# A change to a kernel

A Trainium2 kernel in raw Bass for eight cores. Each change is traced through the code before it is run; then its result is given, and at the end why.

## The inputs

From the reference program:

~~~python
kernel_name = 'mk_perceiver_d1_seqx_r2_5f099f'
~~~

The reference program's inputs, by name, type and shape, before any split over the cores:

~~~text
x: float32 [32, 64, 512]
ctx_512: float32 [32, 512, 256]
L0_xattn_Wq: float32 [512, 512]
L0_xattn_bq: float32 [512]
L0_xattn_Wk: float32 [256, 512]
L0_xattn_bk: float32 [512]
L0_xattn_Wv: float32 [256, 512]
L0_xattn_bv: float32 [512]
L0_attn_Wq: float32 [512, 512]
L0_attn_bq: float32 [512]
L0_attn_gq: float32 [512]
L0_attn_betaq: float32 [512]
L0_attn_Wk: float32 [512, 512]
L0_attn_bk: float32 [512]
L0_attn_gk: float32 [512]
L0_attn_betak: float32 [512]
L0_attn_Wv: float32 [512, 512]
L0_attn_bv: float32 [512]
L0_attn_gv: float32 [512]
L0_attn_betav: float32 [512]
L0_attn_Wfq: float32 [512, 512]
L0_attn_bfq: float32 [512]
L0_attn_Wfk: float32 [512, 512]
L0_attn_bfk: float32 [512]
L0_attn_ga: float32 [512]
L0_attn_ba: float32 [512]
L0_attn_W1: float32 [512, 2048]
L0_attn_b1: float32 [2048]
L0_attn_W2: float32 [2048, 512]
L0_attn_b2: float32 [512]
L0_ffn_gate_w: float32 [512, 8]
L0_ffn_experts: float32 [8, 512, 512]
~~~

## The kernel

This version passes the check below. Parts that the changes do not touch are left out, as marked.

~~~python
import concourse.bass as bass
from concourse import mybir
from contextlib import ExitStack
CORES = 8
B, NQ, D = 32, 64, 512
BC = B // CORES
NK, KD = 512, 256
H, DH = 16, 32
MLP = 2048
E, SLOTS = 8, 8
P = 128
TOK = BC * NQ
T = TOK // P
BPT = P // NQ
DC, CC, KC = D // P, KD // P, NK // P
HC = P // DH
KVW = P + HC
ROWB = BC * HC
LN_EPS, GATE_MIN, DEN_EPS = 1e-5, 1e-6, 1e-6
SINKHORN_ROUNDS = 8
BS = BPT * SLOTS
# ... lines 22 to 43 left out
PIECES = WHOLE // PARTED
# ... lines 45 to 49 left out
for _name, _width in [("ident", P), ("block_mask", KVW), ("off_batch", TOK), ("head_of_row", H), ("row_to_feature", P),
                      ("row_is_bc", BC * DC), ("same_batch", P), ("slot_code", P), ("token_id", 1), ("probe_mask", HC),
# ... lines 52 to 54 left out
CONST_WIDTH = _at
# ... lines 56 to 88 left out
def build(nc, d, out):
# ... lines 90 to 98 left out
    with ctx:
        def sb(name, shape, dt=fp32):
            return ctx.enter_context(nc.sbuf_tensor(name, shape, dt))
        def sem(name):
            return ctx.enter_context(nc.semaphore(name))
        cst = sb("cst", [P, CONST_WIDTH])
        c = {n: cst[:, a:b] for n, (a, b) in CONST_COLS.items()}
        rows = sb("rows", [P, len(ROWS), D])
# ... lines 107 to 111 left out
        res = sb("res", [P, T, D])
# ... lines 113 to 124 left out
        oT = sb("oT", [P, 2, CC, TOK], f32r)
# ... lines 126 to 130 left out
        area = sb("area", [P, 2 * BC * NK * CC])
        HALF = BC * NK * CC
        ctxs = area[:, 0:HALF].rearrange("p (b k c) -> p b k c", b=BC, k=KC)
        ctxT = area[:, HALF:2 * HALF].rearrange("p (c b k) -> p c b k", c=CC, b=BC)
        W = T * D
        at = [0]
        def place(width):
            at[0] += width
            return area[:, at[0] - width:at[0]]
        qn = place(W).rearrange("p (t f) -> p t f", t=T)
        pqT = qn.rearrange("p t f -> p (t f)").rearrange("p (c q) -> p c q", c=DC)
        kv = place(BC * DC * KVW)
        kn = kv[:, 0:W].rearrange("p (t f) -> p t f", t=T)
        kv = kv.rearrange("p (b c w) -> p b c w", b=BC, c=DC)
# ... lines 145 to 148 left out
        kept = area[:, 0:KEPT * D].rearrange("p (n f) -> p n f", n=KEPT)
        held = area[:, KEPT * D:KEPT * D + PARTED * UNIT].rearrange("p (j k f) -> p j k f", j=PARTED, k=2)
        tail_at = KEPT * D + PARTED * UNIT
        wonT = area[:, tail_at:tail_at + 2 * T * P].rearrange("p (g t r) -> p g t r", g=2, t=T)
        routedT = area[:, tail_at + 2 * T * P:tail_at + 2 * T * P + DC * T * ROUTED].rearrange("p (k r) -> p k r", k=DC)
# ... lines 154 to 156 left out
        on = place(W).rearrange("p (t f) -> p t f", t=T)
# ... lines 158 to 161 left out
        s0kv = place(BC * DC * HC).rearrange("p (b c h) -> p b c h", b=BC, c=DC)
        aT = sb("aT", [P, CC * TOK])
        o32 = aT[:, :].rearrange("p (t c) -> p t c", t=T)
        aT = aT[:, :].rearrange("p (c q) -> p c q", c=CC)
# ... lines 166 to 170 left out
        probe = sb("probe", [P, DC, BC])
# ... lines 172 to 176 left out
        s0in = sb("s0in", [P, T, BPT * DC])
# ... lines 178 to 180 left out
        RB = BPT * DH
        by_row = c["ident"][0:RB, 0:RB].rearrange("p (b r) -> p r b", b=BPT)[:, 0:R, :]
# ... lines 183 to 191 left out
        spare_T = pT[:, :, :, :].rearrange("p t k q -> p (t k q)")
        routed = (spare_T[:, 0:D], spare_T[:, D:D + WIDTH])
        def native(u):
            return (g32.rearrange("p s f q -> p (s f q)"), spare, spare_T)[U_W1.index(u)]
        def half(u, w):
            if u in BORROWED:
                return (qT, kT)[u - U_EXP][:, w].rearrange("p c q -> p (c q)")
            return ring[:, slot_of(u), w, :]
        gate_of = sb("gate_of", [P, R])
        NORMS = ["x", "x1", "q", "k", "v", "o", "y"]
        bn_all = sb("bn_all", [P, len(NORMS), T, 9])
        bn = {n: bn_all[:, i] for i, n in enumerate(NORMS)}
        mv = {n: sb("mv_" + n, [P, T, 2]) for n in NORMS}
        rstd = {n: sb("rstd_" + n, [P, T]) for n in NORMS}
        banks = ctx.enter_context(nc.psum_tensor("banks", [P, 8, 512], fp32))
        col_inv = banks[:, 1, 2 * R:3 * R]
        row_sum = banks[:, 1, 3 * R:3 * R + T]
        XT_BANKS = {"x": (2, 3), "x1": (2, 3), "o": (6, 4), "y": (6, 7)}
        XT_NTH = {"x": 0, "x1": 1, "o": 2, "y": 3}
        GATE_BANK = 0
        RAW_BANK = 1
        S0_BANKS = (5, 1)
        s0_of = [banks[:, b, 2:3] for b in S0_BANKS]
        XQ_BANKS, XK_BANKS = (0, 1, 6, 7), slice(2, 4)
        Q_BANKS, K_BANKS, V_BANKS = (0, 4), (1, 5), (6, 2)
        QT_BANKS, KT_BANKS = (7, 3), (0, 4)
        LOGIT_BANKS, FK_BANKS = QT_BANKS, K_BANKS
        FQ_BANKS = (5, 4)
        KV_PAIRS = ((0, 6), (2, 4))
        ND_PAIRS = (0, 2)
        ON_BANKS = (7, 5)
        H1_BANKS = (0, 1, 7, 5)
        EXPERT_BANKS = (4, 5, 6, 7)
        GATHER_BANKS, ROUTED_BANKS, WON_BANK = (0, 2), (3, 0), 1
        SCATTERS = [(0, 0, PIECES), (1, 0, PIECES // 2), (1, PIECES // 2, PIECES)]
        def piece(n):
            return slice(n * WIDTH, (n + 1) * WIDTH)
        def scattered(t, a, b):
            return banks[:, t * PIECES + a:t * PIECES + b, 0:WIDTH]
        def bank(k):
            return banks[:, k, :]
        def two_banks(k):
            return banks[:, k:k + 2, 0:2 * KVW].rearrange("p a (k w) -> p a k w", k=2)
        def split(ap, n):
            return ap.rearrange("p (a b) -> p a b", a=n)
        def bc(ap, n, shape):
            return ap.unsqueeze(n).broadcast_to(shape)
        def chunks(ap):
            return split(ap, 2)
        def logits_of(t):
            b = bank(LOGIT_BANKS[t])
            return b[:, 0:P], b[:, P:P + 1]
        def scores_of(t):
            b = bank(LOGIT_BANKS[t])
            return b[:, 2 * P:2 * P + H], b[:, 3 * P:3 * P + BPT * DC]
        def q_bank(f):
            return bank(XQ_BANKS[f])[:, 0:TOK]
        def tile_cols(t):
            return slice(t * P, (t + 1) * P)
# ... lines 251 to 257 stand in the diff
        lo_dve, lo_pool = sem("lo_dve"), sem("lo_pool")
        unit_mm = sem("unit_mm")
        tile0_mm = sem("tile0_mm")
        mv_ready = {n: sem("mv_ready_" + n) for n in NORMS}
        rstd_ready = {n: sem("rstd_ready_" + n) for n in NORMS}
        norm_ready = {n: sem("norm_ready_" + n) for n in NORMS}
        dve_chain, pool_chain = sem("dve_chain"), sem("pool_chain")
        zeroed, idle_ready = sem("zeroed"), sem("idle_ready")
        bias_high, bias_ready, vec_high, vec_pairs = (sem(n) for n in ("bias_high", "bias_ready", "vec_high", "vec_pairs"))
        quads_ready = sem("quads_ready")
        gs_mm, raw_mm, raw_ready, mean_ready = (sem(n) for n in ("gs_mm", "raw_mm", "raw_ready", "mean_ready"))
        xn_added, res_ready = [sem(f"xn_added{t}") for t in range(T)], sem("res_ready")
        xT_mm, xT_hi, xT_lo = sem("xT_mm"), sem("xT_hi"), sem("xT_lo")
        qT_hi, qT_lo = sem("qT_hi"), sem("qT_lo")
        aT_ready, s0_mm, s0_ready = sem("aT_ready"), sem("s0_mm"), sem("s0_ready")
        sc_mm, abias_ready, probs_ready, rl_ready = (sem(n) for n in ("sc_mm", "abias_ready", "probs_ready", "rl_ready"))
        pT_mm, pT_ready, pv_mm, o_ready = (sem(n) for n in ("pT_mm", "pT_ready", "pv_mm", "o_ready"))
        oT_mm, oT_hi, oT_lo = sem("oT_mm"), sem("oT_hi"), sem("oT_lo")
        x1_ready, x2_ready = sem("x1_ready"), sem("x2_ready")
        QT_mm, QT_hi, QT_lo = sem("QT_mm"), sem("QT_hi"), sem("QT_lo")
        KT_mm, KT_hi, KT_lo = sem("KT_mm"), sem("KT_hi"), sem("KT_lo")
        ones_set, zero_done = sem("ones_set"), sem("zero_done")
        tanh_0, tanh_q, pq_ready = sem("tanh_0"), sem("tanh_q"), sem("pq_ready")
        tanh_k, pk_ready = sem("tanh_k"), sem("pk_ready")
        pm_ready, lg_mm, lm_ready, exp_ready = sem("pm_ready"), sem("lg_mm"), sem("lm_ready"), sem("exp_ready")
        score_ready, ex_mm, a32_ready = sem("score_ready"), sem("ex_mm"), sem("a32_ready")
        kv_mm, kv_block, kv_ready, nd_mm = sem("kv_mm"), sem("kv_block"), sem("kv_ready"), sem("nd_mm")
        g_raw, g_ready = sem("g_raw"), sem("g_ready")
        gl_mm, gates_ready = sem("gl_mm"), sem("gates_ready")
        cs_mm, sink_done, gates_mm, picks_ready, picks_mm = (
            sem(n) for n in ("cs_mm", "sink_done", "gates_mm", "picks_ready", "picks_mm"))
        kept_ready, added, x3_ready, out_done = (sem(n) for n in ("kept_ready", "added", "x3_ready", "out_done"))
        in_gathered = [sem(f"in_gathered{i}") for i in range(2)]
        won_zeroed, chosen_ready, won_ready, won_mm, wonT_ready = (
            sem(n) for n in ("won_zeroed", "chosen_ready", "won_ready", "won_mm", "wonT_ready"))
        gather_mm, routedT_ready, routed_mm, routed_ready, scatter_mm = (
            sem(n) for n in ("gather_mm", "routedT_ready", "routed_mm", "routed_ready", "scatter_mm"))
        def wait_low(eng, u):
            on_pool = u in POOL_UNITS
            eng.wait_ge(lo_pool if on_pool else lo_dve, len([v for v in split_upto(u) if (v in POOL_UNITS) == on_pool]))
        def wait_high(eng, u):
            if u == U_XQ:
                eng.wait_ge(first_high, 1)
            else:
                eng.wait_ge(hi_split, len(split_upto(u)) - 1)
        def wait_unit(eng, u):
            if u in NATIVE:
                eng.wait_ge(in_native, 16 * (U_W1.index(u) + 1))
            else:
                eng.wait_ge(in_unit[in_stage(u)], 16 * (SPLIT.index(u) // STAGES + 1))
        NTH = {"x_v": 1, "q": 2, "k": 3, "v": 4, "fk": 5, "w2": 6, "experts": 7}
        LAST_UNIT = {"x_v": U_XV, "q": U_Q + 1, "k": U_K + 1, "v": U_V + 1, "fk": U_FK + 1, "w2": U_EXP - 1}
        def wait_tile(eng, n, t):
            if t == 0:
                eng.wait_ge(tile0_mm, NTH[n])
            else:
                eng.wait_ge(unit_mm, finished(LAST_UNIT[n]))
        def whole(i, j):
            if i == 0:
                return rows[:, 2 * j:2 * j + 2, :] if j < WHOLE else held[:, j - WHOLE]
            return split(stage[:, second_half(j), :], 2)
        def wait_expert(eng, e, t):
            if t == 0:
                eng.wait_ge(tile0_mm, NTH["experts"] + e)
            else:
                eng.wait_ge(unit_mm, U_EXP + 2 * (e + 1))
        def low(eng, u):
            wait_high(eng, u)
            return eng.tensor_tensor(half(u, 1), stage[:, in_stage(u), :], half(u, 0).bitcast(fp32), ALU.subtract)
        block = ctx.enter_context(nc.Block())
        @block.sync
        def _(sp):
            def unit(u):
                if u in NATIVE:
                    if u == U_W1[0]:
                        sp.wait_ge(pT_mm, T)
                        sp.wait_ge(pv_mm, T)
                    sp.dma_start(native(u), d["weights"][u]).then_inc(in_native, 16)
                else:
                    n = SPLIT.index(u)
                    if n >= STAGES:
# ... lines 339 to 352 stand in the diff
                sp.dma_start(area[:, part], d["ctx"][:, part]).then_inc(in_ctx[t], 16)
                if t == 0:
                    sp.dma_start(cst[:, P:CONST_WIDTH], d["consts"][:, P:CONST_WIDTH]).then_inc(in_const, 16)
                    sp.wait_ge(xT_mm, T)
                    for q in range(QUADS):
                        sp.dma_start(bias_raw[q * DH:q * DH + 2, :], d["bias"][q]).then_inc(in_bias, 16)
            for u in range(4, 8):
                unit(u)
            sp.dma_start(rows[:, :, :], d["rows"].partition_broadcast(P)).then_inc(in_rows, 16)
            for u in LOADED[8:]:
                unit(u)
            for t in range(T):
                sp.wait_ge(norm_ready["o"], t + 1)
            for j in range(GATHERED):
                sp.dma_start(whole(0, j), d["weights"][U_GATHERED + j].rearrange("p (k f) -> p k f", k=2))\
                    .then_inc(in_gathered[0], 16)
            for j in range(GATHERED):
                wait_low(sp, SPLIT[len(SPLIT) + j - STAGES])
                sp.dma_start(whole(1, j), d["weights"][U_GATHERED + GATHERED + j].rearrange("p (k f) -> p k f", k=2))\
                    .then_inc(in_gathered[1], 16)
            for n, (t, a, b) in enumerate(SCATTERS):
                part = slice(a * WIDTH, b * WIDTH)
                sp.wait_ge(x3_ready, n + 1)
                sp.dma_start(out[t][:, part], res[:, t, part]).then_inc(out_done, 16)
            sp.wait_ge(out_done, 16 * len(SCATTERS))
        @block.gpsimd
        def _(pool):
            count = [0]
            def edge(ins):
                ins.then_inc(pool_chain, 1)
                count[0] += 1
                return count[0]
            def rsqrt(n, t):
                pool.wait_ge(mv_ready[n], t + 1)
                pool.tensor_tensor(rstd[n][:, t:t + 1], mv[n][:, t, 1:2], minus_half[:, :], ALU.pow)\
                    .then_inc(rstd_ready[n], 1)
            done = [0]
            def lows(upto):
                for u in split_upto(upto)[done[0]:]:
                    if u in POOL_UNITS:
                        low(pool, u).then_inc(lo_pool, 1)
                done[0] = len(split_upto(upto))
            def quads():
                pool.wait_ge(in_const, 16)
                for q in range(QUADS):
                    pool.tensor_scalar(quad_of[:, q, :], c["ones"], c["block_mask"][:, P + q:P + q + 1], None, ALU.mult)\
                        .then_inc(quads_ready, 1)
            def add_norm(t):
                pool.wait_ge(norm_ready["x1"], t + 1)
                pool.tensor_tensor(res[:, t, :], res[:, t, :], xn[:, t, :], ALU.add).then_inc(xn_added[t], 1)
            v = edge(pool.memset(minus_half[:, :], -0.5))
            pool.memset(pm[:, :, :, :], 0.0).then_inc(zeroed, 1)
            pool.wait_ge(pool_chain, v)
            for t in range(T):
                rsqrt("x", t)
            lows(0)
            pool.wait_ge(vec_high, 1)
            pool.tensor_tensor(bk_pair[:, :, 1], col["x_bk"], bk_pair[:, :, 0].bitcast(fp32), ALU.subtract).then_inc(vec_pairs, 1)
            lows(3)
            quads()
            lows(4)
            rsqrt("x1", 0)
            lows(6)
            rsqrt("x1", 1)
            pool.wait_ge(pv_mm, T)
            pool.memset(sv[:, :, :, P:KVW], 1.0).then_inc(ones_set, 1)
            def residual(t):
                pool.wait_ge(norm_ready["o"], t + 1)
                pool.wait_ge(xn_added[t], 1)
                pool.tensor_tensor(res[:, t, :], res[:, t, :], on[:, t, :], ALU.add).then_inc(res_ready, 1)
            rsqrt("q", 0)
            lows(8)
            rsqrt("k", 0)
            lows(9)
            rsqrt("q", 1)
            lows(12)
            rsqrt("k", 1)
            lows(10)
            rsqrt("v", 0)
            lows(11)
            rsqrt("v", 1)
            add_norm(1)
            lows(U_W1[3])
            lows(U_W1[3] + 1)
            rsqrt("o", 0)
            lows(U_W1[3] + 3)
            rsqrt("o", 1)
            residual(0)
            residual(1)
            pool.wait_ge(unit_mm, finished(U_W1[EARLY - 1]))
            pool.memset(won, 0.0).then_inc(won_zeroed, 1)
            lows(U_EXP - 1)
            for t in range(T):
# ... lines 446 to 453 stand in the diff
                for u in upto[done[0]:]:
                    wait_unit(act, u)
                    if freed_by(u) >= 0:
                        act.wait_ge(unit_mm, finished(freed_by(u)))
                    act.copy(half(u, 0), stage[:, in_stage(u), :]).then_inc(hi_split, 1)
                done[0] = max(done[0], len(upto))
            def high_halves(dst, t, bk, mm, nth, ready):
                act.wait_ge(mm, nth)
                for i in range(2):
                    act.copy(dst[:, 0, 2 * i:2 * i + 2, tile_cols(t)], split(bank(bk), DC)[:, 2 * i:2 * i + 2, :])\
                        .then_inc(ready, 1)
            def norm_high(n, t):
                high_halves(xT, t, XT_BANKS[n][t], xT_mm, XT_NTH[n] * T + t + 1, xT_hi)
            norm_high("x", 0)
            norm_high("x", 1)
            highs(1)
            act.wait_ge(in_cols, 16)
            act.copy(bk_pair[:, :, 0], col["x_bk"]).then_inc(vec_high, 1)
            highs(2)
            for u in range(2):
                act.wait_ge(unit_mm, U_XQ + u + 1)
                for o in range(2):
                    f = 2 * u + o
                    act.activation(qT[:, 0, f, :], q_bank(f), ACT.Identity,
                                   bias=col["x_bq"][:, f:f + 1]).then_inc(qT_hi, 1)
            act.activation(phi0[:, :], col["bfk"], ACT.Tanh).then_inc(tanh_0, 1)
            act.wait_ge(unit_mm, U_XK + 1)
            act.copy(aT, banks[:, XK_BANKS, 0:TOK]).then_inc(aT_ready, 1)
            def cross_probs(t):
                act.wait_ge(abias_ready, t + 1)
                act.activation(probs[:, t, :], bank(6 + t), ACT.Exp, bias=abias[:, t:t + 1],
                               accum_out=lsum[:, t:t + 1]).then_inc(probs_ready, 1)
            def probs_copy(t):
                act.wait_ge(pT_mm, t + 1)
                act.copy(pT[:, t], split(bank(2 + t), KC)).then_inc(pT_ready, 1)
            def attended_copy(t):
                act.wait_ge(pv_mm, t + 1)
                act.wait_ge(rl_ready, t + 1)
                act.activation(o32[:, t, :], bank(t)[:, 0:KD], ACT.Copy, scale=rl[:, t:t + 1]).then_inc(o_ready, 1)
            def attended_high(t):
                act.wait_ge(oT_mm, t + 1)
                act.copy(oT[:, 0, :, tile_cols(t)], split(bank(2 + t)[:, 0:CC * P], CC)).then_inc(oT_hi, 1)
            highs(3)
            cross_probs(0)
            probs_copy(0)
            cross_probs(1)
            act.wait_ge(in_const, 16)
            act.wait_ge(in_bias, 16 * QUADS)
            for i in range(2):
                act.activation(bias[:, i * D:(i + 1) * D], bias_raw[:, i * D:(i + 1) * D], ACT.Copy, scale=c["bias_sign"])\
                    .then_inc(bias_high, 1)
            attended_copy(0)
            probs_copy(1)
            attended_high(0)
            highs(5)
            attended_copy(1)
# ... lines 510 to 516 stand in the diff
                high_halves(qT, t, QT_BANKS[t], QT_mm, t + 1, QT_hi)
            def keys_high(t):
                high_halves(kT, t, KT_BANKS[t], KT_mm, t + 1, KT_hi)
            def probe_exp(t):
                act.wait_ge(lm_ready, t + 1)
                lw, s0_exp = logits_of(t)
                act.activation(lw, lw, ACT.Exp, bias=lneg[:, t, 1:2], accum_out=lsm[:, t, 0:1])
                act.activation(s0_exp, lneg[:, t, 1:2], ACT.Exp).then_inc(exp_ready, 1)
            def key_features(t):
                wait_tile(act, "fk", t)
                act.activation(pk[:, t, :], bank(FK_BANKS[t]), ACT.Tanh).then_inc(tanh_k, 1)
            def query_features(u):
                act.wait_ge(unit_mm, finished(U_FQ + u))
                halves = chunks(bank(FQ_BANKS[u]))
                for o in range(2):
                    f = 2 * u + o
                    ins = act.activation(halves[:, o, :], halves[:, o, :], ACT.Tanh, bias=col["bfq"][:, f:f + 1])
                ins.then_inc(tanh_q, 1)
                act.wait_ge(tanh_q, u + 1)
                act.activation(pqT[:, 2 * u:2 * u + 2, :], halves, ACT.Identity, bias=1.0).then_inc(pq_ready, 1)
            def second_blocks(t):
                act.wait_ge(kv_mm, t + 1)
                for h in range(HC):
                    act.activation(kv[:, t * BPT + 1, :, h * DH:(h + 1) * DH].rearrange("p (a k) w -> p a k w", a=2),
                                   two_banks(KV_PAIRS[t][1])[:, :, :, h * DH:(h + 1) * DH], ACT.Copy,
                                   scale=c["block_mask"][:, P + h:P + h + 1]).then_inc(kv_block, 1)
            def attended_T(t):
                act.wait_ge(xn_added[t], 1)
                act.wait_ge(xT_mm, XT_NTH["o"] * T + t + 1)
                for i in range(2):
                    act.copy(raw_T[:, t, 2 * i:2 * i + 2], split(bank(XT_BANKS["o"][t]), DC)[:, 2 * i:2 * i + 2]).then_inc(a32_ready, 1)
            queries_high(0)
            highs(12)
            keys_high(0)
            highs(13)
            queries_high(1)
            highs(11)
            probe_exp(0)
            key_features(0)
            keys_high(1)
            highs(U_W1[3])
            query_features(0)
            second_blocks(0)
            probe_exp(1)
            highs(U_W1[3] + 1)
            query_features(1)
            highs(U_W1[3] + 2)
            key_features(1)
            attended_T(0)
            second_blocks(1)
            norm_high("o", 0)
            highs(U_W1[3] + 4)
            attended_T(1)
            norm_high("o", 1)
            highs(STAGES + U_FK + 1)
            for u in range(MLP_UNITS):
                act.wait_ge(unit_mm, finished(U_W1[u]))
                if u >= 2:
                    act.wait_ge(g_ready, u - 1)
                for o in range(2):
# ... lines 577 to 580 left out
                highs(splittable(U_W1[u] - (u < EARLY)))
# ... lines 582 to 585 left out
            highs(U_GATHERED - 1)
# ... lines 587 to 604 left out
        def _(dve):
# ... lines 606 to 642 left out
            def norm_low(n, t):
                low_halves(xT, t, XT_BANKS[n][t], xT_hi, XT_NTH[n] * T + t, xT_lo)
# ... lines 645 to 648 left out
            for t in range(T):
                dve.wait_ge(in_x[t], 16)
                stats("x", t, res[:, t, :])
            for t in range(T):
                norm("x", t, xn[:, t, :], res[:, t, :])
            wait_unit(dve, U_XQ)
            dve.tensor_copy(half(U_XQ, 0), stage[:, in_stage(U_XQ), :]).then_inc(first_high, 1)
            norm_low("x", 0)
            norm_low("x", 1)
# ... lines 658 to 685 left out
            def attended_low(t):
                dve.wait_ge(oT_hi, t + 1)
                dve.tensor_tensor(oT[:, 1, :, tile_cols(t)], split(bank(2 + t)[:, 0:CC * P], CC),
                                  oT[:, 0, :, tile_cols(t)].bitcast(fp32), ALU.subtract).then_inc(oT_lo, 1)
            for i in range(2):
                dve.wait_ge(bias_high, i + 1)
                part = slice(i * D, (i + 1) * D)
# ... lines 693 to 697 left out
            stats("x1", 0, bank(4))
            norm("x1", 0, xn[:, 0, :], bank(4))
            attended_low(1)
            dve.wait_ge(norm_ready["x1"], 1)
            dve.tensor_tensor(res[:, 0, :], bank(4), xn[:, 0, :], ALU.add).then_inc(xn_added[0], 1)
            norm_low("x1", 0)
            wait_tile(dve, "x_v", 1)
            dve.tensor_tensor(res[:, 1, :], bank(5), res[:, 1, :], ALU.add).then_inc(x1_ready, 1)
            dve.wait_ge(x1_ready, 1)
            stats("x1", 1, res[:, 1, :])
            norm("x1", 1, xn[:, 1, :], res[:, 1, :])
# ... lines 709 to 726 left out
            def probes(t):
                pairs = slice(t * BPT, (t + 1) * BPT)
                dve.wait_ge(QT_mm, t + 1)
                v = edge(dve.tensor_reduce(probe[:, :, pairs], bank(QT_BANKS[t]).rearrange("p (c b q) -> p c b q", c=DC, b=BPT),
# ... lines 731 to 733 left out
                dve.tensor_tensor(pm[:, t, :, t * BPT * HC:(t + 1) * BPT * HC].rearrange("p c (b h) -> p c b h", b=BPT),
                                  bc(probe[:, :, pairs], 3, [P, DC, BPT, HC]),
                                  c["probe_mask"].unsqueeze(1).unsqueeze(1).broadcast_to([P, DC, BPT, HC]), ALU.mult)\
                    .then_inc(pm_ready, 1)
            def probe_max(t):
                lw, _ = logits_of(t)
                dve.wait_ge(lg_mm, t + 1)
                after(edge(dve.tensor_tensor(lw, lw, c["off_batch"][:, tile_cols(t)], ALU.add)))
                after(edge(dve.tensor_reduce(lneg[:, t, 0:1], lw, AX, ALU.max)))
                dve.tensor_scalar(lneg[:, t, 1:2], lneg[:, t, 0:1], 0.0, -1.0, ALU.max, ALU.mult).then_inc(lm_ready, 1)
            def probe_scores(t):
                lw, s0_exp = logits_of(t)
                dve.wait_ge(exp_ready, t + 1)
                after(edge(dve.tensor_tensor(lsm[:, t, 2:3], lsm[:, t, 0:1], s0_exp, ALU.add)))
                after(edge(dve.reciprocal(lsm[:, t, 3:4], lsm[:, t, 2:3])))
                dve.tensor_scalar(lm[:, tile_cols(t)], lw, lsm[:, t, 3:4], None, ALU.mult)
                mine = slice(t * BPT * DC, (t + 1) * BPT * DC)
                dve.scalar_tensor_tensor(s0in[:, t, :], s0_exp.broadcast_to([P, BPT * DC]), lsm[:, t, 3:4],
                                         c["row_is_bc"][:, mine], ALU.mult, ALU.mult).then_inc(score_ready, 1)
            def weighted_keys(t):
                score, by_batch = scores_of(t)
                dve.wait_ge(ex_mm, t + 1)
                after(zk_done)
                s0_done = edge(dve.tensor_tensor(
                    s0kv[:, t * BPT:(t + 1) * BPT], bc(by_batch.rearrange("p (b c) -> p b c", b=BPT), 3, [P, BPT, DC, HC]),
                    zero_key[:, :, :].unsqueeze(1).broadcast_to([P, BPT, DC, HC]), ALU.mult))
                dve.wait_ge(tanh_k, t + 1)
                by_head = pk[:, t, :].rearrange("p (h e) -> p h e", h=H)
                dve.scalar_tensor_tensor(by_head, by_head, 1.0, bc(score, 2, [P, H, DH]), ALU.add, ALU.mult).then_inc(pk_ready, 1)
                return s0_done
            def blocks(t, s0_done):
                dve.wait_ge(kv_mm, t + 1)
                after(s0_done)
                for bt in range(BPT):
                    first = 0 if bt == 0 else P
                    if bt == 1:
                        dve.wait_ge(kv_block, HC * (t + 1))
                    found = two_banks(KV_PAIRS[t][bt])
                    sums = found[:, :, :, P:KVW]
                    after(edge(dve.tensor_tensor(sums, sums, s0kv[:, t * BPT + bt].rearrange("p (a k) h -> p a k h", a=2), ALU.add)))
                    dve.tensor_tensor(
                        kv[:, t * BPT + bt, :, first:KVW].rearrange("p (a k) w -> p a k w", a=2), found[:, :, :, first:KVW],
                        c["block_mask"][:, first:KVW].unsqueeze(1).unsqueeze(1).broadcast_to([P, 2, 2, KVW - first]), ALU.mult)\
                        .then_inc(kv_ready, 1)
            def products(t):
                return two_banks(ND_PAIRS[t])
            def inverses(t):
                dve.wait_ge(nd_mm, t + 1)
                after(edge(dve.tensor_scalar(den[:, t, :, :].rearrange("p (a k) h -> p a k h", a=2),
                                             products(t)[:, :, :, P:KVW], DEN_EPS, None, ALU.add)))
                return edge(dve.reciprocal(den[:, t, :, :], den[:, t, :, :]))
            def attended(t):
                after(inverses(t))
                for a in range(2):
                    v = edge(dve.tensor_tensor(
                        bank(ON_BANKS[t])[:, a * 256:(a + 1) * 256].rearrange("p (k h e) -> p k h e", k=2, h=HC),
                        products(t)[:, a, :, 0:P].rearrange("p k (h e) -> p k h e", h=HC),
                        bc(den[:, t, 2 * a:2 * a + 2, :], 3, [P, 2, HC, DH]), ALU.mult))
                after(v)
                stats("o", t, bank(ON_BANKS[t]))
            def attended_norm(t):
# ... lines 795 to 802 stand in the diff
            project("q", 1)
            queries_low(0)
            probes(0)
            queries(1)
            keys_low(0)
            project("k", 1)
            lows(13)
            keys(1)
            probe_max(0)
            queries_low(1)
            project("v", 0)
            probe_scores(0)
            keys_low(1)
            values(0)
            s0_done = weighted_keys(0)
            probes(1)
            project("v", 1)
            values(1)
            probe_max(1)
            blocks(0, s0_done)
            probe_scores(1)
            attended(0)
            s0_done = weighted_keys(1)
            attended_norm(0)
            blocks(1, s0_done)
            norm_low("o", 0)
            attended(1)
            attended_norm(1)
            norm_low("o", 1)
            lows(STAGES + U_FK + 1)
            for u in range(MLP_UNITS):
                dve.wait_ge(g_raw, u + 1)
                if u >= G_SLOTS:
                    dve.wait_ge(unit_mm, U_W2[u - G_SLOTS] + 1)
                after(edge(dve.tensor_copy(gT[:, u % G_SLOTS, 0], g32[:, u % 2])))
                dve.tensor_tensor(gT[:, u % G_SLOTS, 1], g32[:, u % 2], gT[:, u % G_SLOTS, 0].bitcast(fp32), ALU.subtract)\
                    .then_inc(g_ready, 1)
                lows(splittable(U_W1[u] - (u < EARLY)))
            def x2(t):
                wait_tile(dve, "w2", t)
                dve.wait_ge(res_ready, t + 1)
                dve.tensor_tensor(res[:, t, :], bank(2 + t), res[:, t, :], ALU.add).then_inc(x2_ready, 1)
                dve.wait_ge(x2_ready, t + 1)
                stats("y", t, res[:, t, :])
            def y_norm(t):
                norm("y", t, y[:, t, :], res[:, t, :])
            def gate_mean(t):
                dve.wait_ge(rstd_ready["y"], t + 1)
                dve.tensor_scalar(mean_part[:, t, :], gate_sum[:, :], mv["y"][:, t, 0:1], rstd["y"][:, t:t + 1], ALU.mult, ALU.mult)\
                    .then_inc(mean_ready, 1)
            def gate_values(t):
                dve.wait_ge(mean_ready, t + 1)
                dve.wait_ge(gl_mm, t + 1)
                return edge(dve.scalar_tensor_tensor(gates[:, t * E:(t + 1) * E], bank(GATE_BANK)[:, t * E:(t + 1) * E],
                                                     rstd["y"][:, t:t + 1], mean_part[:, t, :], ALU.mult, ALU.subtract))
            dve.wait_ge(gs_mm, 1)
            after(edge(dve.tensor_reduce(gate_sum[:, :], bank(GATE_BANK)[:, T * E:(T + DC) * E].rearrange("p (c e) -> p e c", c=DC),
                                         AX, ALU.add)))
            x2(0)
# ... lines 862 to 866 left out
            norm_low("y", 0)
# ... lines 868 to 872 left out
            for r in range(SINKHORN_ROUNDS):
# ... lines 874 to 880 left out
                if r == 1:
                    norm_low("y", 1)
# ... lines 883 to 887 left out
            dve.tensor_tensor(picks[0:RB].rearrange("p (r b s) -> p r b s", r=R, b=BPT),
                              top_f[0:RB].unsqueeze(1).unsqueeze(1).broadcast_to([RB, R, BPT, SLOTS]),
                              bc(by_row, 3, [RB, R, BPT, SLOTS]), ALU.mult).then_inc(picks_ready, 1)
# ... lines 891 to 912 left out
            for i, n in enumerate(ADD_ORDER):
# ... lines 914 to 922 left out
                dve.scalar_tensor_tensor(res[:, t, :], product, gate_of[:, t * E + e:t * E + e + 1], res[:, t, :],
                                         ALU.mult, ALU.add).then_inc(added, 1)
                last[t] = i + 1
            for n, (t, a, b) in enumerate(SCATTERS):
                part = split(res[:, t, a * WIDTH:b * WIDTH], b - a)
# ... lines 928 to 931 left out
        def _(pe):
# ... lines 933 to 963 left out
                pe.wait_ge(bias_ready, i // QUADS + 1)
                pe.wait_ge(quads_ready, q + 1)
                pe.matmul(out_, quad_of[:, q, :], bias[:, at:at + D], start=first, stop=False)
            def moving(u, out_, x, first=False, last=True, between=lambda k: None, ready=lambda l: None):
                wait_high(pe, u)
                for n, (w, l) in enumerate(PARTS):
                    if w == 0:
                        ready(l)
                    else:
                        wait_low(pe, u)
                    for k in range(2):
                        ins = pe.matmul(out_, x(l, k), half(u, w)[:, k * D:(k + 1) * D],
                                        start=(first and k == 0 and n == 0), stop=(last and k == 1 and n == len(PARTS) - 1))
                        between(2 * n + k)
                return ins
            def projection(u, t, bks, xT_, bias_=None, ready=lambda l, i: None, between=lambda: None, within=lambda k: None):
                if bias_ is not None:
                    add_bias(bank(bks[t]), bias_)
                for i in range(2):
                    ins = moving(u + i, bank(bks[t]), lambda l, k: xT_[:, l, 2 * i + k, tile_cols(t)], last=(i == 1),
                                 ready=lambda l: ready(l, i), between=lambda k: within(6 * i + k))
                    if t == T - 1:
                        ins.then_inc(unit_mm, 1)
                    if i == 0:
                        between()
                if t == 0:
                    ins.then_inc(tile0_mm, 1)
            def norm_transposes(n, t, bk, src, mm):
                pe.wait_ge(norm_ready[n], t + 1)
                transposes(bk, lambda k: src[:, t, k * P:(k + 1) * P], DC).then_inc(mm, 1)
            def x_transposes(n, t, src):
                norm_transposes(n, t, XT_BANKS[n][t], src, xT_mm)
            def half_ready(n, t, i, l=1):
                pe.wait_ge(xT_lo if l == 1 else xT_hi, 2 * (XT_NTH[n] * T + t) + i + 1)
            def both_ready(n):
                def ready(l, k):
                    if k % 2 == 0:
                        half_ready(n, T - 1, k // 2, l)
                return ready
            pe.wait_ge(idle_ready, 1)
            def load_up(n, bk=7):
                for _ in range(n):
                    pe.matmul(bank(bk), res[:, 0, 0:P], res[:, 0, :], start=True, stop=True)
            keep_clock(8)
            pe.wait_ge(in_x[0], 16)
            load_up(1)
            pe.wait_ge(in_ident, 16)
            pe.matmul(bank(4), ident, res[:, 0, :], start=True, stop=False)
            for t in range(T):
                x_transposes("x", t, xn)
            load_up(1)
            for u in range(2):
                stationary(U_XQ + u, [q_bank(2 * u + o) for o in range(2)], xT, both_ready("x") if u == 0 else lambda l, k: None,
                           BY_PART if u == 0 else BY_OUTPUT)
            def by_key_bias(t):
                for k in range(DC):
                    for l in range(2):
                        ins = pe.matmul(bank(S0_BANKS[t])[:, 0:2], qT[:, l, k, tile_cols(t)], bk_pair[:, k, :],
                                        start=(k == 0 and l == 0), stop=(k == DC - 1 and l == 1))
                ins.then_inc(s0_mm, 1)
# ... lines 1024 to 1032 stand in the diff
                        ins = pe.matmul(bank(6 + t)[bt * NQ:(bt + 1) * NQ, :], aT[:, k, b * NQ:(b + 1) * NQ], ctxT[:, k, b, :],
                                        start=(k == 0), stop=(k == CC - 1))
                ins.then_inc(sc_mm, 1)
            by_key_bias(1)
            def probs_transposes(t):
                pe.wait_ge(probs_ready, t + 1)
                transposes(2 + t, lambda k: probs[:, t, k * P:(k + 1) * P], KC).then_inc(pT_mm, 1)
            def probs_context(t, chunks=range(KC)):
                pe.wait_ge(in_ctx[t], 16)
                pe.wait_ge(pT_ready, t + 1)
                for k in chunks:
                    for bt in range(BPT):
                        ins = pe.matmul(bank(t)[bt * NQ:(bt + 1) * NQ, 0:KD], pT[:, t, k, bt * NQ:(bt + 1) * NQ],
                                        ctxs[:, t * BPT + bt, k, :], start=(k == 0), stop=(k == KC - 1))
                if k == KC - 1:
                    ins.then_inc(pv_mm, 1)
            def attended_transposes(t):
                pe.wait_ge(o_ready, t + 1)
                transposes(2 + t, lambda k: o32[:, t, k * P:(k + 1) * P], CC).then_inc(oT_mm, 1)
            def attended_values(t):
                moving(U_XV, bank(4 + t), lambda l, k: oT[:, l, k, tile_cols(t)],
                       ready=lambda l: pe.wait_ge((oT_hi, oT_lo)[l], t + 1))\
                    .then_inc(unit_mm if t == T - 1 else tile0_mm, 1)
            probs_transposes(0)
            probs_context(0)
            probs_transposes(1)
            add_bias(bank(4), "x_bv", first=False)
            attended_transposes(0)
            add_bias(bank(5), "x_bv")
            probs_context(1, range(KC // 2))
            attended_values(0)
            probs_context(1, range(KC // 2, KC))
            add_bias(bank(Q_BANKS[0]), "bq")
            attended_transposes(1)
            add_bias(bank(K_BANKS[0]), "bk")
            add_bias(bank(V_BANKS[0]), "bv")
            x_transposes("x1", 0, xn)
            attended_values(1)
            pe.wait_ge(xn_added[0], 1)
            add_bias(bank(Q_BANKS[1]), "bq")
            def query_transposes(t):
                norm_transposes("q", t, QT_BANKS[t], qn, QT_mm)
            def key_transposes(t):
                norm_transposes("k", t, KT_BANKS[t], kn, KT_mm)
            def probe_logits(t):
                pe.wait_ge(pm_ready, t + 1)
                pe.wait_ge(KT_lo, 2 * (t + 1))
                lw, _ = logits_of(t)
                for l in range(2):
                    for k in range(DC):
                        ins = pe.matmul(lw[k * DH:(k + 1) * DH, :], pm[:, t, k, :], kT[:, l, k, tile_cols(t)].bitcast(fp32),
                                        start=(l == 0), stop=(l == 1))
                ins.then_inc(lg_mm, 1)
            def token_scores(t):
                pe.wait_ge(score_ready, t + 1)
                score, by_batch = scores_of(t)
                pe.matmul(score, lm[:, tile_cols(t)], c["head_of_row"], start=True, stop=True)
                pe.matmul(by_batch, c["row_to_feature"], s0in[:, t, :], start=True, stop=True).then_inc(ex_mm, 1)
            def key_features(t, within=lambda k: None):
                if t == 1:
# ... lines 1093 to 1099 left out
            def keys_by_values(t):
# ... lines 1101 to 1105 left out
                for k in range(DC):
                    for bt in range(BPT):
# ... lines 1108 to 1111 left out
            def by_queries(t, u):
                pe.wait_ge(pq_ready, u + 1)
                pe.wait_ge(kv_ready, BPT * (t + 1))
                pe.wait_ge(kv_block, HC * (t + 1))
                for k in range(2 * u, 2 * u + 2):
                    for bt in range(BPT):
                        b = t * BPT + bt
# ... lines 1119 to 1134 left out
            projection(U_Q, 0, Q_BANKS, xT, ready=lambda l, i: half_ready("x1", 0, i, l))
            add_bias(bank(V_BANKS[1]), "bv")
            projection(U_K, 0, K_BANKS, xT, between=lambda: x_transposes("x1", 1, xn))
            projection(U_Q, 1, Q_BANKS, xT, ready=lambda l, i: half_ready("x1", 1, i, l))
# ... lines 1139 to 1186 left out
            def raw_transposes(t):
                pe.wait_ge(x2_ready, t + 1)
                transposes(RAW_BANK, lambda k: res[:, t, k * P:(k + 1) * P], DC).then_inc(raw_mm, 1)
# ... lines 1190 to 1209 left out
            def routing(n):
# ... lines 1211 to 1223 left out
                if n == LAST_ROUND + 6:
                    pe.wait_ge(sink_done, SINKHORN_ROUNDS)
                    for b in range(BPT):
# ... lines 1227 to 1283 left out
            def from_parted(t, pieces):
                for n in pieces:
                    mine = slice(n * P // PIECES, (n + 1) * P // PIECES)
                    ins = pe.matmul(scattered(t, n, n + 1)[:, 0, :], wonT[mine, 1, t, :], routed[1][mine, :], start=False, stop=True)
# ... lines 1288 to 1295 left out
def constants():
# ... lines 1297 to 1304 left out
    b, hd, real = rest // HC % BC, rest % HC, rest < ROWB
# ... lines 1306 to 1310 left out
    put("row_is_bc", real[:, None] & ((b * DC + chunk)[:, None] == np.arange(BC * DC)[None, :]))
# ... lines 1312 to 1319 left out
def kernel(**inputs):
# ... lines 1321 to 1345 left out
    rows = np.stack([vector(n) for n in ROWS])
# ... lines 1347 to 1349 left out
    consts = constants()
    maps = []
    for core in range(CORES):
        x = a["x"][core * BC:(core + 1) * BC].reshape(T, P, D)
        cx = a["ctx_512"][core * BC:(core + 1) * BC]
        ctx = cx.reshape(BC, KC, P, KD).transpose(2, 0, 1, 3).reshape(P, BC * NK * CC)
        ctxT = cx.reshape(BC, NK, CC, P).transpose(3, 2, 0, 1).reshape(P, BC * NK * CC)
        maps.append({"in_x": np.ascontiguousarray(x), "in_ctx": np.ascontiguousarray(ctx), "in_ctxT": np.ascontiguousarray(ctxT),
                     "in_weights": weights, "in_cols": cols, "in_rows": rows, "in_bias": bias, "in_consts": consts})
# ... lines 1359 to 1364 left out
    return np.concatenate([r["out"].reshape(BC, NQ, D) for r in results], 0)
~~~

## The check

Each version is built for the chip and then run in the instruction-level simulator with its race detector on. The run must end, and the outputs must be finite and agree with the reference within bounds. A version can fail by a data race, a semaphore race, a deadlock, NaN or inf, wrong values, a read of memory that it has not written, or a refusal by the build. The simulator fills memory that was never written with NaN and refuses most reads of bytes that still belong to an earlier tile.

## Change 1, to the kernel above

~~~diff
--- before.py
+++ after.py
@@ -251,7 +251,7 @@
         in_x = [sem(f"in_x{t}") for t in range(T)]
         in_ident, in_const, in_cols, in_rows, in_bias = (
             sem(n) for n in ("in_ident", "in_const", "in_cols", "in_rows", "in_bias"))
-        in_ctx, in_ctxT = ([sem(f"{n}{t}") for t in range(T)] for n in ("in_ctx", "in_ctxT"))
+        in_ctx, in_ctxT = [sem(f"in_ctx{t}") for t in range(T)], sem("in_ctxT")
         in_unit = [sem(f"in_unit{s}") for s in range(STAGES)]
         in_native = sem("in_native")
         first_high, hi_split = sem("first_high"), sem("hi_split")
@@ -339,14 +339,13 @@
                         wait_low(sp, SPLIT[n - STAGES])
                     sp.dma_start(stage[:, in_stage(u), :], d["weights"][u]).then_inc(in_unit[in_stage(u)], 16)
             sp.dma_start(res[:, 0, :], d["x"][0]).then_inc(in_x[0], 16)
+            sp.dma_start(res[:, 1, :], d["x"][1]).then_inc(in_x[1], 16)
+            sp.dma_start(cst[:, 0:P], d["consts"][:, 0:P]).then_inc(in_ident, 16)
             unit(0)
             unit(1)
             sp.dma_start(cols[:, :], d["cols"]).then_inc(in_cols, 16)
             unit(2)
-            for t in range(T):
-                mine = slice(t * BPT, (t + 1) * BPT)
-                sp.dma_start(ctxT[:, :, mine, :], d["ctxT"].rearrange("p (c b k) -> p c b k", c=CC, b=BC)[:, :, mine, :])\
-                    .then_inc(in_ctxT[t], 16)
+            sp.dma_start(area[:, HALF:2 * HALF], d["ctxT"]).then_inc(in_ctxT, 16)
             unit(3)
             for t in range(T):
                 part = slice(t * HALF // T, (t + 1) * HALF // T)
@@ -446,8 +445,6 @@
                 rsqrt("y", t)
         @block.scalar
         def _(act):
-            act.dma_start(res[:, 1, :], d["x"][1]).then_inc(in_x[1], 16)
-            act.dma_start(cst[:, 0:P], d["consts"][:, 0:P]).then_inc(in_ident, 16)
             done = [0]
             def highs(upto):
                 upto = split_upto(min(upto, U_GATHERED - 1))[1:]
@@ -510,7 +507,7 @@
             attended_high(1)
             highs(6)
             norm_high("x1", 0)
-            highs(8)
+            highs(7)
             norm_high("x1", 1)
             highs(9)
             def queries_high(t):
@@ -795,8 +792,8 @@
                 b = bank(ON_BANKS[t])
                 scale("o", t, on[:, t, :], b, "ba", centre("o", t, b, b, "ga"))
             project("q", 0)
+            norm_low("x1", 1)
             dve.wait_ge(in_rows, 16)
-            norm_low("x1", 1)
             queries(0)
             project("k", 0)
             keys(0)
@@ -1024,9 +1021,9 @@
             stationary(U_XK, [banks[:, XK_BANKS][:, o, 0:TOK] for o in range(2)], qT, lambda l, k: pe.wait_ge((qT_hi, qT_lo)[l], k + 1), BY_INPUT)
             pe.wait_ge(vec_pairs, 1)
             by_key_bias(0)
+            pe.wait_ge(in_ctxT, 16)
             pe.wait_ge(aT_ready, 1)
             for t in range(T):
-                pe.wait_ge(in_ctxT[t], 16)
                 for k in range(CC):
                     for bt in range(BPT):
                         b = t * BPT + bt
~~~

### Trace

1. Hunks in the diff's order.
- Semaphores: `in_ctxT` changes from a list of T = 2 to one semaphore. `in_ctx` stays a list of two.
- SP queue: the loads of `res[:, 1, :]` (`in_x[1]`) and `cst[:, 0:P]` (`in_ident`) are added after the load of `res[:, 0, :]`. The two per-tile `ctxT` loads become one load of `area[:, HALF:2 * HALF]`.
- ACT: the two DMA starts at the head of its program are removed.
- ACT: `highs(8)` before `norm_high("x1", 1)` becomes `highs(7)`. `highs(9)` still follows.
- DVE: `norm_low("x1", 1)` moves ahead of the `in_rows` wait. It touches `xT` tile 1 and bank 3.
- PE: one `pe.wait_ge(in_ctxT, 16)` before the `aT_ready` wait replaces the per-tile waits in the loop.

2. Shape and layout of the new `ctxT` load. HALF = BC * NK * CC = 4 * 512 * 2 = 4096 columns. The host builds `ctxT` as `reshape(P, BC * NK * CC)` after `transpose(3, 2, 0, 1)`, so a row is ordered (CC, BC, NK). The view is `area[:, HALF:2 * HALF].rearrange("p (c b k) -> p c b k", c=CC, b=BC)`, the same order. The old code viewed `d["ctxT"]` as `p (c b k)` and copied batches 0..1, then 2..3. One flat copy writes the same bytes at the same places. Partition is dim 0 on the SBUF side, with a contiguous row of 16 KiB, and 128 partitions stay far below the descriptor limit. The copy is legal.

3. Does the count match? The one DMA has `.then_inc(in_ctxT, 16)` and the wait is `pe.wait_ge(in_ctxT, 16)`. The Trainium skill (DMA: Bandwidth & Descriptors) states that only the full 16 means all data has landed, and that two DMAs in flight on one semaphore can fill each other's count. Here exactly one DMA uses the semaphore, so 16 is full completion. The first reader is `ctxT[:, k, b, :]` in the score matmul for t = 0, k = 0, b = 0; the last is b = 3, k = 1. Both stand behind the wait on the in-order PE queue. Is any printed use left as `in_ctxT[t]`? The printed loads and waits are all converted; a use in left-out lines cannot be seen, and the diff names only these.

4. Does the new load collide with the `ctxs` loads? Those write `part = slice(t * HALF // T, ...)`, columns 0..2047 and 2048..4095. The new one writes 4096..8191. They are disjoint. Tiles later placed in `area`, such as `qn` and `kv`, are written after PE results that follow the score matmuls; the DMA completed before those matmuls. No later write of the new DMA remains open.

5. Loads of `res[:, 1, :]` and `ident` on SP. Readers: DVE `dve.wait_ge(in_x[t], 16)` before `stats`, and PE `pe.wait_ge(in_ident, 16)` before the matmul using `ident`. Each semaphore still gets 16 from one DMA. PE's `load_up` reads only `res[:, 0, ...]` after `in_x[0]`. The second constants load covers `P:CONST_WIDTH`, disjoint from 0:P. Can SP block before issuing them? They follow `res[:, 0, :]` directly with no wait ahead in the printed lines. `sp.wait_ge(xT_mm, T)`, which needs both tiles and `ident`, comes much later. No cycle appears. On ACT nothing waited on the removed issues except through these semaphores.

6. `highs(7)`. Unit numbers: XQ 0 and 1, XK 2, XV 3, Q 4 and 5, K 6 and 7, V 8 and 9, as `projection` uses `u + i` and SP loads `range(4, 8)` then the rest; the constants' own lines are left out. `highs` walks `upto[done[0]:]`, so `highs(7)` splits unit 7 and `highs(9)` then splits 8 and 9. No unit is skipped or repeated, and the order of `hi_split` increments is unchanged, so `wait_high` counts still name the same units.

7. Can delaying the split of unit 8 deadlock? `norm_high("x1", 1)` waits `xT_mm` >= 1 * 2 + 1 + 1 = 4. The fourth increment is `x_transposes("x1", 1, xn)`, issued as `between` in `projection(U_K, 0, ...)`, after unit 6's matmuls. Before it PE needs units 4, 5 and 6 in both halves, tile 0 of `xT`, and `norm_ready["x1"]` at 2. The highs for 4..6 were made by `highs(5)` and `highs(6)`. Pool's `lows(6)` precedes `rsqrt("x1", 1)`, and pool's `lows(8)` comes later.

8. Could DVE need the high half of unit 8 before `norm("x1", 1)`? From `stats("x1", 0, bank(4))` to `norm("x1", 1, ...)` the lines are printed and hold no `lows`. A `lows(8)` before `stats("x1", 0)` would already have stopped the old version: ACT reaches `norm_high("x1", 0)` with only `highs(6)` done, and that waits for the tile 0 norm. DVE lows left out after `norm("x1", 1)` do not hold PE for unit 8, since low halves go in order and 4..6 come first. The transposes therefore arrive, ACT passes, and unit 8 is split next. The suspicion closes.

9. Can pool stall? Its `lows(8)` follows `rsqrt("q", 0)`, which needs DVE's q statistics, hence PE's `projection(U_Q, 0)`. That stands before the K projection and needs no unit above 5. If pool owns unit 8, it waits for `highs(9)`, which follows `norm_high("x1", 1)`, already shown reachable. If pool owns unit 7, its high half is done by `highs(7)`. SP's `wait_low` for stage reuse follows the same order, and no V load is needed to produce the x1 transposes.

10. `xT` tile 1 being overwritten sooner. `norm_high("x1", 1)` writes `xT[:, 0, ..., tile 1]`, read earlier by the XQ `stationary` matmuls. The `xT_mm` wait at 4 is met by a PE transpose issued far later. The Trainium skill (TensorE) says MATMULs start and complete in program order, so the old reads are finished. The removed wait on unit 8's slot was not needed for this.

11. DVE swap. `norm_low("x1", 1)` calls `low_halves(xT, t, XT_BANKS[n][t], xT_hi, ...)`, reading bank 3 and `xT`, writing the low half. It reads nothing from `rows`. The body of `low_halves` is left out, but its gate is `xT_hi`, passed as before. `queries(0)` still comes after `dve.wait_ge(in_rows, 16)`, so `rows` has landed before its consumers there. Does the wait now form a cycle? `in_rows` comes from SP after units 4..7, whose stage waits, if any, concern earlier units' lows. `norm_low("x1", 1)` waits on ACT and PE, which need no DVE work beyond `norm("x1", 1)` and the lows discussed. The DVE's `project("q", 0)` still precedes both.

12. Bank 3 around the swap. PE's next transpose into bank 3 is `QT_BANKS[1]` for q tile 1, which needs `norm_ready["q"]` at 2 and follows `projection(U_Q, 1)` with its `half_ready` waits on `xT_lo` for tile 1. Both readers of bank 3 have finished by then. Moving the low halves earlier only widens that margin.

13. PE wait order. `in_ctxT` is now waited on before `aT_ready`. ACT's `aT` copy waits only on `unit_mm` >= U_XK + 1, incremented by matmuls already issued. SP issues the ctxT load ahead of its `xT_mm` wait. Neither depends on the other.

14. Weighing. No fault follows from the printed lines. The riskiest new access is PE's read of `ctxT` for both tiles under one semaphore; `pe.wait_ge(in_ctxT, 16)` against the single 16-increment DMA closes it. The riskiest reorder is `highs(7)`, closed by PE needing only units up to 6 before the x1 tile 1 transposes. The forecast is that the version passes, with the remaining doubt in left-out lines.

Verdict before the run: it passes the check (chance of passing: 95 in 100).

### Result

The version passed the check. It also gave the right result on a Trainium2 chip.

## Why change 1 passed

A near version failed with a data race:

~~~text
RaceCondition: Single-core race (core 0)
READ(rows) without proper synchronization with prior op WRITE(rows) that updates in_rows to 16, but this READ only waited on in_rows >= 0. The prior op is SDMA packets on HWDGE queue of SP (qSPDynamicHW) engines 0,1,2,3,4,5,6,7,8,9,10,11,12,13,14,15 (#20 on engine 0).
Prior Instruction I-73 :  SP DMACopy out=[dt.float32@rows_set:[[4096, 128], [1, 4096]]] in=[dt.float32@in_rows_set:[[0, 128], [1, 4096]]] queue=qSPDynamicHW mode=Copy oob_is_err=True cce_op=AluOpType.bypass single_packet=False ant_dge_precooked=True  update:S[in_rows]+=16
[cut]
~~~

From that version to this one:

~~~diff
--- before.py
+++ after.py
@@ -794,4 +794,5 @@
             project("q", 0)
             norm_low("x1", 1)
+            dve.wait_ge(in_rows, 16)
             queries(0)
             project("k", 0)
~~~

The easiest place to break is the DVE queue, where this change moves `norm_low("x1", 1)` ahead of the `in_rows` wait. SP loads `rows` with a DMA ending in `.then_inc(in_rows, 16)`. A wait on `in_rows` orders a DVE read after it only at 16, not at a lower count, because the Trainium skill says that only the full 16 means all data has landed. The order is now `project("q", 0)`, `norm_low("x1", 1)`, `dve.wait_ge(in_rows, 16)`, `queries(0)`. The low halves read bank 3 and `xT`, so they can run before `rows` lands.

The near version lacks exactly that wait line. Its message reports a READ of `rows` that "only waited on in_rows >= 0" against SP's DMA I-73. The cut message does not name the reading instruction. It is likely the vector work of `queries(0)`, whose body is left out. Restoring the one wait removed the reported race.

The other edits keep their own order. The single `ctxT` DMA gives 16 to `in_ctxT`, and PE waits for 16 before the first score matmul. `in_x[1]` and `in_ident` still each get 16 from one load. Unit 8's high half, now in `highs(9)`, is not needed for the tile 1 transposes that release `norm_high("x1", 1)`.

The trace in hindsight. The forecast was right. Step 11 decided it: `queries(0)` still follows `dve.wait_ge(in_rows, 16)`, and the moved `norm_low("x1", 1)` reads nothing from `rows`. The near version's race confirms the importance of that wait. Step 14 instead ranked the `ctxT` read as riskiest, and the race shown lies on `rows`. Steps 6 to 9 rested on left-out unit constants and on left-out DVE lines before `stats("x1", 0, bank(4))` and after `norm("x1", 1, ...)`. Step 11 rested on the left-out bodies of `low_halves` and `queries`. The pass settles that no deadlock or race arises there in the simulator. The chip run separately gave the right result.

To carry over. When a wait on a DMA semaphore is moved past other work on an engine, check that the work now ahead of it does not touch the loaded buffer and that the wait for the full 16 still stands before the first reader.
